# A change to a kernel

A Trainium2 kernel in raw Bass. Each change is traced through the code before it is run; then its result is given, and at the end why.

## The inputs

From the reference program:

~~~python
kernel_name = 'mk_xattn_seq_d2_seqx_r4_d86a6b'
~~~

The reference program's inputs, by name, type and shape:

~~~text
x: float32 [16, 512, 256]
ctx_1024: float32 [16, 64, 256]
itok_BxS_0_255: int32 [16, 512]
L0_xattn_gamma_q: float32 [256]
L0_xattn_gamma_kv: float32 [256]
L0_xattn_Wq: float32 [256, 256]
L0_xattn_Wk: float32 [256, 256]
L0_xattn_Wv: float32 [256, 256]
L0_xattn_Wo: float32 [256, 256]
L1_xattn_Wq: float32 [256, 256]
L1_xattn_bq: float32 [256]
L1_xattn_Wk: float32 [256, 256]
L1_xattn_bk: float32 [256]
L1_xattn_Wv: float32 [256, 256]
L1_xattn_bv: float32 [256]
L1_xattn_Wf: float32 [256, 256]
L1_xattn_bf: float32 [256]
L1_xattn_ln_gamma: float32 [256]
L1_xattn_ln_beta: float32 [256]
~~~

## The kernel

This version passes the check below. Parts that the changes do not touch are left out, as marked.

~~~python
import concourse.bass as bass
from concourse import mybir
from contextlib import ExitStack
B, T, D, K, H = 16, 512, 256, 64, 16
HD = D // H
P = 128
DC = D // P
TT = T // P
SHIFTS = 3
HPH = H // DC
EPS_RMS = 1.1920929e-07
EPS_DEN = 1e-06
LN_EPS = 1e-05
CT = B * K // P
RING = 3
C_ID, C_SEL, C_POS, C_EPS, C_END = 0, 128, 224, 225, 226
CENTRE, UP, DOWN = range(SHIFTS)
def xattn_pair(nc: bass.Bass, xT, ctx, ctxT, idx, vectors, wq0T, wk0T, wv0T, wo0T,
               wq1, wk1, wv1, wf1, bf1, ln_g, ln_b, consts, out):
    f32 = mybir.dt.float32
    f32r = mybir.dt.float32r
    i32 = mybir.dt.int32
    ALU = mybir.AluOpType
    ACT = mybir.ActivationFunctionType
    AX = mybir.AxisListType
    es = ExitStack()
    with es:
        def sb(name, shape, dt=f32):
            return es.enter_context(nc.sbuf_tensor(name, shape, dt))
        def sem(name):
            return es.enter_context(nc.semaphore(name))
# ... lines 32 to 38 left out
        lng_row = sb("lng_row", [P, D])
# ... lines 40 to 70 left out
        xp_hi = sb("xp_hi", [P, DC, T], f32r)
        xp_lo = sb("xp_lo", [P, DC, T], f32r)
# ... lines 73 to 84 left out
        xsq, q0, xpT, q1T = (bufs[:, n, :].rearrange("p (c t) -> p c t", c=DC) for n in (0, 3, 4, 5))
        zn, zo = (bufs[:, n, :].rearrange("p (j d) -> p j d", j=TT) for n in (6, 7))
        def rows(t):
            return t.rearrange("p a b -> p (a b)").rearrange("p (t d) -> p t d", d=D)
# ... lines 89 to 100 left out
        ps = es.enter_context(nc.psum_tensor("ps", [P, 8, 512], f32))
# ... lines 102 to 122 left out
            "den_ready", "dcl_ready", "rden_ready", "wn_ready", "vg_mm", "att_ready", "sum_ready", "o_mm", "oh_ready", "ol_ready"))
        xp_mm, xp_ready, xph_ready, xpl_ready, q1_mm, q1_ready, scT_mm, scT_cp, sc_mm = map(sem, (
            "xp_mm", "xp_ready", "xph_ready", "xpl_ready", "q1_mm", "q1_ready", "scT_mm", "scT_cp", "sc_mm"))
        nmax_ready, ex_ready, rsum_ready, enf_ready = map(sem, (
            "nmax_ready", "ex_ready", "rsum_ready", "enf_ready"))
        eT_mm, eT_ready, z_mm = map(sem, ("eT_mm", "eT_ready", "z_mm"))
        stats_ready, parts_ready, gap_ready, mean_ready, var_ready, rstd_ready, nbias_ready = map(sem, (
            "stats_ready", "parts_ready", "gap_ready", "mean_ready", "var_ready", "rstd_ready", "nbias_ready"))
        twice_ready = sem("twice_ready")
        kvs_zero = [sem(f"kvs_zero_{r}") for r in range(2)]
        kvs_in = [sem(f"kvs_in_{r}") for r in range(2)]
        zn_ready, zg_ready, zo_ready, out_done = map(sem, ("zn_ready", "zg_ready", "zo_ready", "out_done"))
        half_prod, half_sum, half_turn, half_oh, half_ol, half_xp_mm, half_xp, half_xph, half_xpl = map(sem, (
            "half_prod", "half_sum", "half_turn", "half_oh", "half_ol", "half_xp_mm", "half_xp", "half_xph", "half_xpl"))
        half_q1_mm, half_q1, half_scT, half_scT_cp, half_sc, half_nmax, half_ex, half_rsum, half_enf, half_eT_mm, half_eT, half_z = map(sem, (
            "half_q1_mm", "half_q1", "half_scT", "half_scT_cp", "half_sc", "half_nmax", "half_ex", "half_rsum", "half_enf", "half_eT_mm", "half_eT", "half_z"))
        fin_stats, fin_sums, fin_gap, fin_mean, fin_var, fin_pow, fin_nbias, fin_norm, fin_scaled, fin_out = map(sem, (
            "fin_stats", "fin_sums", "fin_gap", "fin_mean", "fin_var", "fin_pow", "fin_nbias", "fin_norm", "fin_scaled", "fin_out"))
        fin_centred = [sem("fin_centred_old"), sem("fin_centred_last")]
        fin_rows = [[sem(f"fin_rows_{m}_{h}") for h in range(2)] for m in range(2)]
        def out_rows(j, at=0, cols=D):
            at += (j % 2) * D
            return ps[:, 6 + j // 2, at:at + cols]
        def tile_pair(t, u):
            return t[:, 2 * u:2 * u + 2, :].rearrange("p h k -> p (h k)")
        block = es.enter_context(nc.Block())
        def steps(step):
            for s in range(1, B + 1):
                e, a, f, b, n = (i if 0 <= i < B else None for i in (s, s - 1, s - 2, s - 3, s - 4))
                step(e, a, f, b, n)
        def f32_view(t):
            return t.bitcast(f32)
        LAST = B - 1
        OLD = B - 2
        HALF_TURN, HALF_O0, HALF_Q1, HALF_SC, HALF_OUT = (0, 1), (5, 2), ((3, 0), (2, 1)), (5, 2), ((0, 3), (1, 4))
        OLD_SC = 4
        FIN_ORDER = ((0, 0), (0, 1), (1, 0), (1, 1))
        def half_rows(h):
            return slice(2 * h * P, (2 * h + 2) * P)
        def half_bank(bank):
            return ps[:, bank, :].rearrange("p (c t) -> p c t", c=DC)
        def half_out(h, i, at=0, cols=D):
            return ps[:, HALF_OUT[h][i], at:at + cols]
        def half_scores(h):
            return ps[:, HALF_SC[h], P:2 * P].rearrange("p (i n) -> p i n", n=K)
        def half_exps(h):
            return ps[:, HALF_SC[h], 0:P].rearrange("p (i n) -> p i n", n=K)
        old_scores = ps[:, OLD_SC, 2 * P:4 * P].rearrange("p (j n) -> p j n", n=K)
        old_exps_rows = ps[:, OLD_SC, 0:2 * P].rearrange("p (j n) -> p j n", n=K)
# ... lines 172 to 182 left out
        KV_BANKS = (6, 7, 4, 0, 4, 5, 2, 3)
        V1_BANKS = (4, 5, 2, 3)
        VF_BANKS = (4, 5, 4, 5)
        Q0_BANKS = (1, 5)
        TURN_BANKS = (3, 2)
# ... lines 188 to 192 left out
        def _(sp):
            def weight(dst, src, done):
                sp.dma_start(dst, src.rearrange("(c p) e -> p c e", p=P)).then_inc(done, 16)
            def context_columns(n):
                cols = slice(n * 512, (n + 1) * 512)
                sp.dma_start(ctxT_sb[:, :, cols], ctxT[:, cols].rearrange("(c p) n -> p c n", p=P)).then_inc(ctxT_in[n], 16)
            def context_rows(n):
                sp.dma_start(ctx_sb[:, 4 * n:4 * n + 4, :],
                             ctx[n * 512:(n + 1) * 512, :].rearrange("(t p) d -> p t d", p=P)).then_inc(ctx_in[n], 16)
            def load(i):
                sp.dma_start(x_ring[:, i % RING, :, :], xT[i].rearrange("(c p) t -> p c t", p=P)).then_inc(x_in, 16)
                sp.dma_start(idx_ring[:, i % RING, :], idx[i].partition_broadcast(P)).then_inc(idx_in, 16)
            def cross(t):
                sp.wait_ge(kv_hi_done, 2 * t + 2)
                sp.wait_ge(kv_lo_done, 2 * t + 2)
                sp.dma_start(f32_view(kv0[K:P, 2 * t, :, :]), f32_view(crossing[t][0:K, :, :])).then_inc(kv_in[t], 16)
                sp.dma_start(f32_view(kv0[0:K, 2 * t + 1, :, :]), f32_view(crossing[t][K:P, :, :])).then_inc(kv_in[t], 16)
            def shifted(i):
                r = i % 2
                sp.wait_ge(kvs_zero[r], 1)
                sp.wait_ge(kv_in[i // 2], 16 if i == 1 else 32)
                if i > 1:
                    sp.wait_ge(kvs_in[r], 64 * (i // 2))
# ... lines 216 to 219 left out
            def final_rows(group):
                sp.wait_ge(vf_copied, 2 * group + 2)
                for half in range(2):
                    for odd in range(2):
                        sp.dma_start(vfd[half * K:(half + 1) * K, 8 * group + odd:8 * group + 8:2, :],
                                     vfn[odd * K:(odd + 1) * K, 4 * group:4 * group + 4, :]).then_inc(vfd_in, 16)
# ... lines 226 to 281 left out
        def _(pool):
            G = nc.gpsimd
            G.memset(minus_half[:, :], -0.5).then_inc(half_set, 1)
            def clear_shifted(r):
                G.tensor_scalar(kvs[r][:, :, :, :].rearrange("p a m d -> p (a m d)"), minus_half[:, 0:1].broadcast_to([P, 4 * D]),
                                0.5, None, ALU.add).then_inc(kvs_zero[r], 1)
            pool.wait_ge(half_set, 1)
            clear_shifted(0)
            def context_scale(n):
                tiles = slice(4 * n, 4 * n + 4)
                pool.wait_ge(cms_done, 4 * n + 4)
                G.tensor_scalar(cmean[:, tiles], cms[:, tiles], 1.0 / D, EPS_RMS, ALU.mult, ALU.add).then_inc(cmean_done, 1)
                pool.wait_ge(cmean_done, n + 1)
                pool.wait_ge(half_set, 1)
                G.tensor_tensor(crs[:, tiles], cmean[:, tiles], minus_half[:, tiles], ALU.pow).then_inc(crs_done, 1)
            def split_x_lo(e):
                pool.wait_ge(xh_ready, 2 * e + 2)
                G.tensor_tensor(x_lo[:, :, :], x_ring[:, e % RING, :, :], f32_view(x_hi[:, :, :]), ALU.subtract).then_inc(xl_ready, 2)
# ... lines 300 to 305 left out
            def norm_factors(n):
                pool.wait_ge(stats_ready, n + 1)
                mean_e, m2_e, mean_o, m2_o = (stats[:, :, i] for i in (1, 2, 4, 5))
                G.tensor_tensor(mean_gap[:, :], mean_e, mean_o, ALU.subtract).then_inc(gap_ready, 1)
                G.tensor_tensor(m2_sum[:, :], m2_e, m2_o, ALU.add).then_inc(parts_ready, 1)
                pool.wait_ge(gap_ready, 2 * n + 1)
                G.tensor_tensor(gap_sq[:, :], mean_gap[:, :], mean_gap[:, :], ALU.mult).then_inc(gap_ready, 1)
                pool.wait_ge(parts_ready, n + 1)
                G.tensor_scalar(m2_part[:, :], m2_sum[:, :], 4.0 / D, 4.0 * LN_EPS, ALU.mult, ALU.add).then_inc(var_ready, 1)
                G.tensor_tensor(mean2[:, :], mean_e, mean_o, ALU.add).then_inc(mean_ready, 1)
                pool.wait_ge(gap_ready, 2 * n + 2)
                pool.wait_ge(var_ready, 2 * n + 1)
                G.tensor_tensor(var4[:, :], m2_part[:, :], gap_sq[:, :], ALU.add).then_inc(var_ready, 1)
                pool.wait_ge(mean_ready, 2 * n + 1)
                G.tensor_scalar(nmean2[:, :], mean2[:, :], -0.5, None, ALU.mult).then_inc(mean_ready, 1)
                pool.wait_ge(var_ready, 2 * n + 2)
                G.tensor_tensor(half_rstd[:, :], var4[:, :], minus_half[:, 0:TT], ALU.pow).then_inc(rstd_ready, 1)
                pool.wait_ge(rstd_ready, n + 1)
                pool.wait_ge(mean_ready, 2 * n + 2)
                G.tensor_tensor(nbias[:, :], nmean2[:, :], half_rstd[:, :], ALU.mult).then_inc(nbias_ready, 1)
            def scale_rows(n):
                pool.wait_ge(zn_ready, 2 * n + 2)
                if n == 0:
                    pool.wait_ge(ln_in, 16 * 2)
                    G.tensor_tensor(lng_twice[:, :], lng_row[:, :], lng_row[:, :], ALU.add).then_inc(twice_ready, 1)
                    pool.wait_ge(twice_ready, 1)
                else:
                    pool.wait_ge(out_done, 16 * n)
                G.tensor_tensor(zo, zn, lng_twice[:, :].unsqueeze(1).broadcast_to([P, TT, D]), ALU.mult).then_inc(zg_ready, 1)
                pool.wait_ge(zg_ready, n + 1)
                G.tensor_tensor(zo, zo, lnb_row[:, :].unsqueeze(1).broadcast_to([P, TT, D]), ALU.add).then_inc(zo_ready, 1)
            def write_rows(n):
                pool.wait_ge(zo_ready, n + 1)
                pool.dma_start(out[n].rearrange("(j p) d -> p j d", p=P), zo).then_inc(out_done, 16)
            def step(e, a, f, b, n):
                if n is not None:
                    norm_factors(n)
                    scale_rows(n)
                if e is not None and e > 1:
                    split_x_lo(e)
                if n is not None:
                    write_rows(n)
            steps(step)
            def half_remainder(h):
                pool.wait_ge(half_xph, h + 1)
                G.tensor_tensor(x_lo[:, :, half_rows(h)], xpT_last[:, :, half_rows(h)], f32_view(x_hi[:, :, half_rows(h)]),
                                ALU.subtract).then_inc(half_xpl, 1)
            def old_remainder():
                for g in (1, 0):
                    pool.wait_ge(xph_ready, 2 * OLD + (2 - g))
                    G.tensor_tensor(xp_lo[:, g, :], xpT[:, g, :], f32_view(xp_hi[:, g, :]), ALU.subtract).then_inc(xpl_ready, 1)
            def final_power(m):
                pool.wait_ge(fin_var, m + 1)
                G.tensor_tensor(fin_rstd_t[:, m, :], fin_var_t[:, m, :], minus_half[:, 0:TT], ALU.pow).then_inc(fin_pow, 1)
            def final_bias(m):
                pool.wait_ge(fin_pow, m + 1)
                pool.wait_ge(fin_mean, m + 1)
                G.tensor_tensor(fin_nbias_t[:, :], fin_nmean_t[:, m, :], fin_rstd_t[:, m, :], ALU.mult).then_inc(fin_nbias, 1)
            def final_gamma(m, h):
                rows_of = fin_rows_t[m][:, 2 * h:2 * h + 2, :]
                pool.wait_ge(fin_norm, h + 1)
                G.tensor_tensor(rows_of, rows_of, lng_row[:, :].unsqueeze(1).broadcast_to([P, 2, D]), ALU.mult).then_inc(fin_scaled, 1)
            def final_beta(m, h, k):
                rows_of = fin_rows_t[m][:, 2 * h:2 * h + 2, :]
                pool.wait_ge(fin_scaled, k + 1)
                G.tensor_tensor(rows_of, rows_of, lnb_row[:, :].unsqueeze(1).broadcast_to([P, 2, D]), ALU.add).then_inc(fin_rows[m][h], 1)
            norm_factors(OLD - 1)
            old_remainder()
            scale_rows(OLD - 1)
            write_rows(OLD - 1)
            half_remainder(1)
            final_power(0)
            final_bias(0)
            final_gamma(0, 0)
            final_power(1)
            final_beta(0, 0, 0)
            pool.wait_ge(out_done, 16 * (B - 2))
        @block.tensor
        def _(pe):
            mm = nc.tensor.matmul
            def keys1(n, e):
                i = 2 * n + e
                for c in range(DC):
                    last = mm(ps[:, K1_BANKS[i], :], raw["k1"][:, c, e * P:(e + 1) * P], ctxT_sb[:, c, n * 512:(n + 1) * 512],
                              start=(c == 0), stop=(c == DC - 1))
                last.then_inc(k1_mm, 1)
            def product(o, hi, lo, m_hi, m_lo, start, stop, done=None):
                mm(o, hi, m_hi, start=start, stop=False)
                mm(o, lo, m_hi, start=False, stop=False)
                last = mm(o, hi, m_lo, start=False, stop=stop)
                if stop and done is not None:
                    last.then_inc(done, 1)
                return last
# ... lines 399 to 410 left out
            def values1(n, e):
                cols = slice(e * P, (e + 1) * P)
                for c in range(DC):
                    product(ps[:, V1_BANKS[2 * n + e], :], v1_hi[:, c, cols], v1_lo[:, c, cols], ct_hi[n][:, c, :], ct_lo[n][:, c, :],
                            c == 0, c == DC - 1, v1_mm)
            def final_values(pair):
                for t in (2 * pair, 2 * pair + 1):
                    for c in range(DC):
                        last = mm(ps[:, VF_BANKS[pair], (t % 2) * D:(t % 2 + 1) * D], v1T[:, c, t * P:(t + 1) * P], wf_raw[:, c, :],
                                  start=(c == 0), stop=(c == DC - 1))
                last.then_inc(vf_mm, 1)
            def weight(name, c, e):
                return (t[name][:, c, e * P:(e + 1) * P] for t in (w_hi, w_lo))
            def shift_rows(i, s, m):
                return kv0[:, i, m, :] if s == CENTRE else kvs[i % 2][:, s - UP, m, :]
            def picked_keys(a, s, bank0):
                for g in range(DC):
                    i = mm(ps[:, bank0 + g, :], shift_rows(a, s, 0)[:, g * P:(g + 1) * P], onehot[:, a % 2, :], start=True, stop=True)
                i.then_inc(kg_mm, 1)
            def picked_values(f, s, bank0):
                for j in range(TT):
                    i = mm(ps[:, bank0 + j // 2, (j % 2) * D:(j % 2 + 1) * D], onehot[:, f % 2, j * P:(j + 1) * P],
                           shift_rows(f, s, 1),
                           start=True, stop=True)
                i.then_inc(vg_mm, 1)
            def centre_keys(a):
                pe.wait_ge(onehot_ready, a + 1)
                if a == 0:
                    pe.wait_ge(kv_first, 16)
                else:
                    pe.wait_ge(kv_in[a // 2], 16 if a == 1 else 32)
                picked_keys(a, CENTRE, 2)
            def up_keys(a):
                pe.wait_ge(kvs_in[a % 2], 64 * (a // 2 + 1))
                picked_keys(a, UP, 6)
            def queries0(a, e):
                for c in range(DC):
                    product(ps[:, Q0_BANKS[e], :], *weight("q0", c, e), x_hi[:, c, :], x_lo[:, c, :], c == 0, c == DC - 1, q0_mm)
            def head_sums(a):
                pe.wait_ge(qk_ready, 3 * a + 3)
                pe.wait_ge(xsq_ready, a + 1)
                for g in range(DC):
                    for s in range(SHIFTS + 1):
                        i = mm(ps[32 * s:32 * s + 32, 0, :], sum_sel[:, g if s < SHIFTS else 2, :],
                               qk[:, s, g, :] if s < SHIFTS else xsq[:, g, :], start=(g == 0), stop=(g == DC - 1))
                i.then_inc(s_mm, 1)
# ... lines 457 to 491 left out
            def step(e, a, f, b, n):
# ... lines 493 to 565 left out
                def queries1(i):
                    for c in (1, 0):
                        if i == 0:
                            pe.wait_ge(xph_ready, 2 * b + (2 - c))
                            pe.wait_ge(xpl_ready, 2 * b + (2 - c))
                        product(ps[:, Q1_BANKS[i], :], *weight("q1", c, i), xp_hi[:, c, :], xp_lo[:, c, :], c == 1, c == 0, q1_mm)
# ... lines 572 to 597 left out
                if b is not None:
# ... lines 599 to 606 left out
                    else:
                        pe.wait_ge(zn_ready, 2 * n + 2)
                    for j in range(TT):
                        for c in range(DC):
# ... lines 611 to 621 left out
            def old_turn():
                pe.wait_ge(sum_ready, 2 * OLD + 2)
                for g in range(DC):
                    for j in range(TT):
                        i = nc.tensor.transpose(ps[:, TURN_BANKS[g], j * P:(j + 1) * P], att[:, 0, j, g * P:(g + 1) * P], ident)
                    i.then_inc(o_mm, 1)
            def last_weights():
                pe.wait_ge(s_cp, LAST + 1)
                for j in range(TT):
                    i = nc.tensor.transpose(ps[:, 0, j * P:(j + 1) * P], s_sb[:, j * P:(j + 1) * P], ident)
                i.then_inc(sT_mm, 1)
            def exps_transposed(n, bank):
                pe.wait_ge(enf_ready, n + 1)
                for pair in range(2):
                    i = nc.tensor.transpose(ps[:, bank, (2 + pair) * P:(3 + pair) * P], tile_pair(enf, pair), ident)
                i.then_inc(eT_mm, 1)
            def output(n, rows_out):
                pe.wait_ge(eT_ready, n + 1)
                for u in range(2):
                    for h in range(2):
                        half = slice(h * K, (h + 1) * K)
                        i = mm(rows_out(2 * h + u), eT[half, u, :], vfd[half, n, :], start=False, stop=True, skip_group_check=True)
                i.then_inc(z_mm, 1)
            def old_project():
                pe.wait_ge(oh_ready, 2 * OLD + 2)
                pe.wait_ge(ol_ready, 2 * OLD + 2)
                for i in (1, 0):
                    for c in range(DC):
                        product(ps[:, O0_BANKS[i], :], *weight("o0", c, i), o_hi[:, c, :], o_lo[:, c, :], c == 0, c == DC - 1, xp_mm)
            def old_queries(i):
                for c in (1, 0):
                    pe.wait_ge(xpl_ready, 2 * OLD + (2 - c))
                    product(ps[:, Q1_BANKS[i], :], *weight("q1", c, i), xp_hi[:, c, :], xp_lo[:, c, :], c == 1, c == 0, q1_mm)
            def old_score():
                for c in range(DC):
                    pe.wait_ge(q1_ready, 2 * OLD + c + 1)
                    for h in range(2):
                        i = mm(ps[h * K:(h + 1) * K, OLD_SC, 0:2 * P], k1T[:, c, OLD * K:(OLD + 1) * K],
                               q1T[:, c, 2 * h * P:(2 * h + 2) * P], start=(c == 0), stop=(c == DC - 1))
                i.then_inc(scT_mm, 1)
            def old_back():
                for j in range(TT):
                    for c in range(DC):
                        mm(out_rows(j, c * P, P), xpT[:, c, j * P:(j + 1) * P], ident,
                           is_transpose=True, start=(j % 2 == 0 and c == 0), stop=False, skip_group_check=True)
            def old_score_rows():
                pe.wait_ge(scT_cp, OLD + 1)
                for u in range(2):
                    i = nc.tensor.transpose(ps[:, OLD_SC, (2 + u) * P:(3 + u) * P], scT[:, u * P:(u + 1) * P], ident)
                i.then_inc(sc_mm, 1)
            def half_transposes(h):
                pe.wait_ge(half_sum, h + 1)
                for g in range(DC):
                    for i in range(2):
                        t = nc.tensor.transpose(ps[:, HALF_TURN[h], (2 * g + i) * P:(2 * g + i + 1) * P],
                                                att[:, 0, 2 * h + i, g * P:(g + 1) * P], ident)
                t.then_inc(half_turn, 1)
            def half_high(name, outs, hi, h, shared):
                for i in range(DC):
                    for c in range(DC):
                        w_high, w_low = weight(name, c, i)
                        mm(outs[i], w_high, hi[:, c, half_rows(h)], start=(c == 0 and not (shared and i)), stop=False, skip_group_check=True)
                        mm(outs[i], w_low, hi[:, c, half_rows(h)], start=False, stop=False, skip_group_check=True)
            def half_low(name, outs, lo, h, done):
                for i in range(DC):
                    for c in range(DC):
                        w_high, w_low = weight(name, c, i)
                        t = mm(outs[i], w_high, lo[:, c, half_rows(h)], start=False, stop=(c == DC - 1), skip_group_check=True)
                    t.then_inc(done, 1)
            def projected(h):
                return [ps[:, HALF_O0[h], i * 2 * P:(i + 1) * 2 * P] for i in range(DC)]
            def queried(h):
                return [ps[:, HALF_Q1[h][i], 0:2 * P] for i in range(DC)]
            def half_project_high(h):
                pe.wait_ge(half_oh, h + 1)
                half_high("o0", projected(h), o_hi, h, True)
            def half_project_low(h):
                pe.wait_ge(half_ol, h + 1)
                half_low("o0", projected(h), o_lo, h, half_xp_mm)
            def half_queries_high(h):
                pe.wait_ge(half_xph, h + 1)
                pe.wait_ge(half_ol, h + 1)
                half_high("q1", queried(h), x_hi, h, False)
            def half_queries_low(h):
                pe.wait_ge(half_xpl, h + 1)
                half_low("q1", queried(h), x_lo, h, half_q1_mm)
            def half_score(h):
                pe.wait_ge(half_q1, 2 * h + 2)
                for c in range(DC):
                    for i in range(2):
                        t = mm(ps[i * K:(i + 1) * K, HALF_SC[h], 0:P], k1T[:, c, LAST * K:(LAST + 1) * K],
                               q1T_last[:, c, (2 * h + i) * P:(2 * h + i + 1) * P], start=(c == 0), stop=(c == DC - 1))
                t.then_inc(half_scT, 1)
            def half_back(h):
                if h == 0:
                    pe.wait_ge(zn_ready, 2 * (OLD - 1) + 2)
                for i in range(2):
                    for c in range(DC):
                        mm(half_out(h, i, c * P, P), xpT_last[:, c, (2 * h + i) * P:(2 * h + i + 1) * P], ident,
                           is_transpose=True, start=(c == 0), stop=False, skip_group_check=True)
            def half_score_rows(h):
                pe.wait_ge(half_scT_cp, h + 1)
                nc.tensor.transpose(ps[:, HALF_SC[h], P:2 * P], scT_last[:, h, :], ident).then_inc(half_sc, 1)
            def half_exps_transposed(h):
                pe.wait_ge(half_enf, h + 1)
                nc.tensor.transpose(ps[:, HALF_SC[h], 2 * P:3 * P], tile_pair(enf_last, h), ident).then_inc(half_eT_mm, 1)
            def half_output(h):
                pe.wait_ge(half_eT, h + 1)
                for i in range(2):
                    keys = slice(i * K, (i + 1) * K)
                    t = mm(half_out(h, i), eT_last[keys, h, :], vfd[keys, LAST, :], start=False, stop=True, skip_group_check=True)
                t.then_inc(half_z, 1)
            old_turn()
            last_weights()
            exps_transposed(OLD - 1, 4)
            output(OLD - 1, out_rows)
            picked_values(LAST, UP, 4)
            old_project()
            pe.wait_ge(wn_ready, LAST + 1)
            picked_values(LAST, DOWN, 0)
            pe.wait_ge(xp_ready, 2 * OLD + 2)
            picked_values(LAST, CENTRE, 2)
            pe.wait_ge(att_ready, 3 * LAST + 1)
            old_queries(0)
            old_queries(1)
            half_transposes(0)
            half_transposes(1)
            old_score()
            half_project_high(0)
            old_score_rows()
            half_project_low(0)
            half_project_high(1)
            half_project_low(1)
            half_queries_high(0)
            half_queries_low(0)
            half_queries_high(1)
            half_queries_low(1)
            pe.wait_ge(zn_ready, 2 * (OLD - 1) + 2)
            old_back()
            half_score(0)
            exps_transposed(OLD, OLD_SC)
            half_score(1)
            half_score_rows(0)
            output(OLD, out_rows)
            half_score_rows(1)
            half_back(0)
            half_back(1)
            half_exps_transposed(0)
            half_exps_transposed(1)
            half_output(0)
            half_output(1)
        @block.scalar
        def _(act):
            A = nc.scalar.activation
            act.dma_start(raw["k1"], wk1.rearrange("(c p) e -> p c e", p=P)).then_inc(wk1_in, 16)
            act.dma_start(vec[:, :, :], vectors).then_inc(vec_in, 16)
            act.dma_start(raw["v0"], wv0T.rearrange("(c p) e -> p c e", p=P)).then_inc(wkv_in, 16)
            act.dma_start(raw["q0"], wq0T.rearrange("(c p) e -> p c e", p=P)).then_inc(wq0_in, 16)
            act.wait_ge(half_set, 1)
            A(warm[:, 4:5], minus_half[:, 0:1], ACT.Gelu)
            def split_context(n):
                act.wait_ge(ctxT_in[n], 16)
                A(ct_hi[n][:, :, :], ctxT_sb[:, :, n * 512:(n + 1) * 512], ACT.Copy).then_inc(ct_hi_ready, 1)
            def context_squares(n):
                act.wait_ge(ctx_in[n], 16)
                for t in range(4 * n, 4 * n + 4):
                    if t:
                        act.wait_ge(cms_done, t)
                    A(scT[:, :], ctx_sb[:, t, :], ACT.Square, accum_out=cms[:, t:t + 1]).then_inc(cms_done, 1)
            def copy_keys1(n, e):
                act.wait_ge(k1_mm, 2 * n + e + 1)
                if n == 0 and e == 0:
                    act.wait_ge(vec_in, 16)
                A(k1T[:, e, n * 512:(n + 1) * 512], ps[:, K1_BANKS[2 * n + e], :], ACT.Gelu,
                  bias=vec[:, 3, e:e + 1]).then_inc(k1_copied, 1)
            def copy_values1(n, e):
                act.wait_ge(v1_mm, 2 * n + e + 1)
                A(v1T[:, e, n * 512:(n + 1) * 512], ps[:, V1_BANKS[2 * n + e], :], ACT.Gelu,
                  bias=vec[:, 4, e:e + 1]).then_inc(v1_copied, 1)
# ... lines 801 to 813 left out
            def split_x_hi(e):
                act.wait_ge(x_in, 16 * e + 16)
                if e > 0:
                    act.wait_ge(q0_mm, 2 * e)
                A(x_hi[:, :, :], x_ring[:, e % RING, :, :], ACT.Copy).then_inc(xh_ready, 2)
            def copy_q0(a, g):
                act.wait_ge(q0_mm, 2 * a + g + 1)
                A(q0[:, g, :], ps[:, Q0_BANKS[g], :], ACT.Copy).then_inc(q0_cp, 1)
            def square_x(a):
                if a > 0:
                    act.wait_ge(s_mm, a)
                A(xsq, x_ring[:, a % RING, :, :], ACT.Square).then_inc(xsq_ready, 1)
# ... lines 826 to 905 left out
            def table(function, k):
                A(warm[:, k:k + 1], minus_half[:, 0:1], function)
            def exps(n, rows_in, rows_out, tiles):
                act.wait_ge(nmax_ready, n + 1)
                for j in tiles:
                    A(rows_out[:, j, :], rows_in[:, j, :], ACT.Exp, bias=nmax[:, j:j + 1],
                      accum_out=ssum[:, j:j + 1]).then_inc(ex_ready, 1)
            def old_round():
                for g in range(DC):
                    act.wait_ge(o_mm, 2 * OLD + g + 1)
                    A(o_hi[:, g, :], ps[:, TURN_BANKS[g], :], ACT.Copy).then_inc(oh_ready, 1)
            def last_sums():
                act.wait_ge(s_mm, LAST + 1)
                A(s_sb[:, :], ps[:, 0, :], ACT.Relu, bias=den_eps).then_inc(s_cp, 1)
            def last_squares():
                act.wait_ge(sT_mm, LAST + 1)
                by_row = w.rearrange("p s j h -> p j s h")
                A(by_row, by_row, ACT.Square).then_inc(w_ready, 1)
            def copy_exps(n, bank):
                act.wait_ge(eT_mm, n + 1)
                A(eT[:, :, :].rearrange("p a t -> p (a t)"), ps[:, bank, 2 * P:4 * P], ACT.Copy).then_inc(eT_ready, 1)
            def normalise_rows(n):
                act.wait_ge(nbias_ready, n + 1)
                act.wait_ge(zg_ready, n)
                for j in range(TT):
                    i = A(zn[:, j, :], out_rows(j), ACT.Identity, bias=nbias[:, j:j + 1], scale=half_rstd[:, j:j + 1])
                i.then_inc(zn_ready, 2)
            def old_round_queries():
                for g in (1, 0):
                    act.wait_ge(xp_ready, 2 * OLD + (2 - g))
                    A(xp_hi[:, g, :], xpT[:, g, :], ACT.Copy).then_inc(xph_ready, 1)
            def old_gelu(i):
                act.wait_ge(q1_mm, 2 * OLD + i + 1)
                A(q1T[:, i, :], ps[:, Q1_BANKS[i], :], ACT.Gelu, bias=vec[:, 2, i:i + 1]).then_inc(q1_ready, 1)
            def old_scores_copy():
                act.wait_ge(scT_mm, OLD + 1)
                A(scT[:, :], ps[:, OLD_SC, 0:2 * P], ACT.Copy).then_inc(scT_cp, 1)
            def half_round(h):
                act.wait_ge(half_turn, h + 1)
                A(o_hi[:, :, half_rows(h)], half_bank(HALF_TURN[h]), ACT.Copy).then_inc(half_oh, 1)
            def half_round_queries(h):
                act.wait_ge(half_xp, h + 1)
                A(x_hi[:, :, half_rows(h)], xpT_last[:, :, half_rows(h)], ACT.Copy).then_inc(half_xph, 1)
            def half_gelu(h):
                for e in range(DC):
                    act.wait_ge(half_q1_mm, 2 * h + e + 1)
                    A(q1T_last[:, e, half_rows(h)], ps[:, HALF_Q1[h][e], 0:2 * P], ACT.Gelu, bias=vec[:, 2, e:e + 1]).then_inc(half_q1, 1)
            def half_exp(h):
                act.wait_ge(half_nmax, h + 1)
                for i in range(2):
                    j = 2 * h + i
                    A(half_exps(h)[:, i, :], half_scores(h)[:, i, :], ACT.Exp, bias=nmax_last[:, j:j + 1],
                      accum_out=ssum_last[:, j:j + 1]).then_inc(half_ex, 1)
            def half_copy_exps(h):
                act.wait_ge(half_eT_mm, h + 1)
                A(eT_last[:, h, :], ps[:, HALF_SC[h], 2 * P:3 * P], ACT.Copy).then_inc(half_eT, 1)
            def final_normalise(m, h):
                act.wait_ge(fin_nbias, 1)
                for i in range(2):
                    j = 2 * h + i
                    last = A(fin_rows_t[m][:, j, :], out_rows(j), ACT.Identity, bias=fin_nbias_t[:, j:j + 1], scale=fin_rstd_t[:, m, j:j + 1])
                last.then_inc(fin_norm, 1)
# ... lines 968 to 995 left out
        def _(dve):
            V = nc.vector
            def context_remainder(n):
                dve.wait_ge(ct_hi_ready, n + 1)
                V.tensor_tensor(ct_lo[n][:, :, :], ctxT_sb[:, :, n * 512:(n + 1) * 512], f32_view(ct_hi[n][:, :, :]),
                                ALU.subtract).then_inc(ct_lo_ready, 1)
            def keys_values_remainder(t):
                dve.wait_ge(kv_hi_done, 2 * t + 2)
                for odd, hi, dst in ((0, kv0[0:K, 2 * t, :, :], crossing[t][0:K, :, :]),
                                     (1, crossing[t][K:P, :, :], kv0[K:P, 2 * t + 1, :, :])):
                    half = slice(odd * K, (odd + 1) * K)
                    V.scalar_tensor_tensor(dst.rearrange("p m d -> p (m d)"), ps[half, KV_BANKS[t], :], crs[half, t:t + 1],
                                           f32_view(hi).rearrange("p m d -> p (m d)"), ALU.mult, ALU.subtract).then_inc(kv_lo_done, 1)
# ... lines 1009 to 1028 left out
            def copy_final_values(pair):
                tiles = slice(2 * pair, 2 * pair + 2)
                dve.wait_ge(vf_mm, pair + 1)
                if pair == 0:
                    dve.wait_ge(wf1_in, 16 * 2)
                V.tensor_tensor(vfn[:, tiles, :], ps[:, VF_BANKS[pair], :].rearrange("p (t d) -> p t d", d=D),
                                bf_row[:, :].unsqueeze(1).broadcast_to([P, 2, D]), ALU.add).then_inc(vf_copied, 1)
            def build_onehot(a):
                dve.wait_ge(idx_in, 16 * a + 16)
                if a > 1:
                    dve.wait_ge(vg_mm, 3 * (a - 1))
                V.tensor_scalar(onehot[:, a % 2, :], idx_ring[:, a % RING, :], pos, None, ALU.is_equal).then_inc(onehot_ready, 1)
            def multiply_keys(a, s, bank0):
                if s == CENTRE:
                    dve.wait_ge(q0_cp, 2 * a + 2)
                    if a > 0:
                        dve.wait_ge(s_mm, a)
                dve.wait_ge(kg_mm, 3 * a + s + 1)
                V.tensor_tensor(qk[:, s, :, :], ps[:, bank0:bank0 + 2, :], q0, ALU.mult).then_inc(qk_ready, 1)
            def picked(bank0):
                return ps[:, bank0:bank0 + 2, :]
            def att_flat(i):
                return att[:, i, :, :].rearrange("p (a j) d -> p a (j d)", a=2)
            def attend(f, i, s, bank0, dst):
                dve.wait_ge(vg_mm, 3 * f + i + 1)
                V.tensor_tensor(dst.rearrange("p a (h d) -> p (a h) d", d=HD),
                                picked(bank0).rearrange("p a (h d) -> p (a h) d", d=HD),
                                wn[:, s, :, :].rearrange("p j h -> p (j h)").unsqueeze(2).broadcast_to([P, TT * H, HD]),
                                ALU.mult).then_inc(att_ready, 1)
# ... lines 1058 to 1073 left out
            def step(e, a, f, b, n):
# ... lines 1075 to 1127 left out
                if f == 0:
# ... lines 1129 to 1131 left out
                    for i, name in enumerate(("o0", "q1")):
                        V.tensor_copy(w_hi[name][:, :, :], raw[name]).then_inc(w1_hi_ready, 1)
                        dve.wait_ge(w1_hi_ready, i + 1)
                        V.tensor_tensor(w_lo[name][:, :, :], raw[name], f32_view(w_hi[name][:, :, :]), ALU.subtract).then_inc(w1_ready, 1)
                if a is not None and f is not None:
                    multiply_keys(a, CENTRE, 2)
# ... lines 1138 to 1147 left out
            def old_sum():
                dve.wait_ge(att_ready, 3 * OLD + 3)
                dve.wait_ge(sum_ready, 2 * OLD + 1)
                V.tensor_tensor(att_flat(0), picked(2), att_flat(1), ALU.add).then_inc(sum_ready, 1)
            def old_exps(n, exps_of):
                dve.wait_ge(ex_ready, TT * (n + 1))
                V.reciprocal(rsum[:, :], ssum[:, :]).then_inc(rsum_ready, 1)
                dve.wait_ge(rsum_ready, n + 1)
                dve.wait_ge(eT_mm, n)
                V.tensor_tensor(enf[:, :, :], exps_of, rsum[:, :].unsqueeze(2).broadcast_to([P, TT, K]), ALU.mult).then_inc(enf_ready, 1)
            def old_remainder(g):
                dve.wait_ge(oh_ready, 2 * OLD + g + 1)
                V.tensor_tensor(o_lo[:, g, :], ps[:, TURN_BANKS[g], :], f32_view(o_hi[:, g, :]), ALU.subtract).then_inc(ol_ready, 1)
            def last_weights():
                dve.wait_ge(w_ready, LAST + 1)
                V.tensor_reduce(den[:, :, :], w.rearrange("p s j h -> p j h s"), AX.X, ALU.add).then_inc(den_ready, 1)
                dve.wait_ge(den_ready, LAST + 1)
                V.tensor_tensor(dcl[:, :, :], den[:, :, :], den_floor.broadcast_to([P, TT, H]), ALU.max).then_inc(dcl_ready, 1)
                dve.wait_ge(dcl_ready, LAST + 1)
                V.reciprocal(rden[:, :, :], dcl[:, :, :]).then_inc(rden_ready, 1)
                dve.wait_ge(rden_ready, LAST + 1)
                V.tensor_tensor(wn[:, :, :, :], w, rden[:, :, :].unsqueeze(1).broadcast_to([P, SHIFTS, TT, H]), ALU.mult).then_inc(wn_ready, 1)
            def last_first():
                dve.wait_ge(wn_ready, LAST + 1)
                dve.wait_ge(o_mm, 2 * OLD + 2)
                attend(LAST, 0, UP, 4, att_flat(0))
            def last_second():
                attend(LAST, 1, DOWN, 0, picked(0))
                dve.wait_ge(att_ready, 3 * LAST + 2)
                dve.wait_ge(sum_ready, 2 * OLD + 2)
                V.tensor_tensor(att_flat(1), picked(0), att_flat(0), ALU.add).then_inc(sum_ready, 1)
            def half_third(h):
                dve.wait_ge(vg_mm, 3 * LAST + 3)
                V.tensor_tensor(ps[:, 2 + h, :].rearrange("p (x d) -> p x d", d=HD), ps[:, 2 + h, :].rearrange("p (x d) -> p x d", d=HD),
                                wn[:, CENTRE, 2 * h:2 * h + 2, :].rearrange("p j h -> p (j h)").unsqueeze(2).broadcast_to([P, 2 * H, HD]),
                                ALU.mult).then_inc(half_prod, 1)
                dve.wait_ge(half_prod, h + 1)
                dve.wait_ge(sum_ready, 2 * LAST + 1)
                V.tensor_tensor(att_flat(0)[:, h, :], ps[:, 2 + h, :], att_flat(1)[:, h, :], ALU.add).then_inc(half_sum, 1)
            def half_query_round(h):
                dve.wait_ge(half_xp, h + 1)
                V.tensor_copy(x_hi[:, :, half_rows(h)], xpT_last[:, :, half_rows(h)]).then_inc(half_xph, 1)
            def final_gamma(h):
                pair = slice(2 * h, 2 * h + 2)
                dve.wait_ge(fin_norm, h + 1)
                V.tensor_tensor(fin_rows_t[0][:, pair, :], fin_rows_t[0][:, pair, :],
                                lng_row[:, :].unsqueeze(1).broadcast_to([P, 2, D]), ALU.mult).then_inc(fin_scaled, 1)
            def final_beta(h, k):
                pair = slice(2 * h, 2 * h + 2)
                dve.wait_ge(fin_scaled, k + 1)
                V.tensor_tensor(fin_rows_t[0][:, pair, :], fin_rows_t[0][:, pair, :],
                                lnb_row[:, :].unsqueeze(1).broadcast_to([P, 2, D]), ALU.add).then_inc(fin_rows[0][h], 1)
            def older_stats(n, tiles):
                dve.wait_ge(z_mm, n + 1)
                for j in tiles:
                    i = V.bn_stats(stats[:, j, :], out_rows(j))
                if j == TT - 1:
                    i.then_inc(stats_ready, 1)
            def old_residual(g):
                dve.wait_ge(xp_mm, 2 * OLD + (2 - g))
                V.tensor_tensor(xpT[:, g, :], ps[:, O0_BANKS[g], :], x_ring[:, OLD % RING, g, :], ALU.add).then_inc(xp_ready, 1)
            def half_remainder(h):
                dve.wait_ge(half_oh, h + 1)
                V.tensor_tensor(o_lo[:, :, half_rows(h)], half_bank(HALF_TURN[h]), f32_view(o_hi[:, :, half_rows(h)]),
                                ALU.subtract).then_inc(half_ol, 1)
            def half_residual(h):
                dve.wait_ge(half_xp_mm, 2 * h + 2)
                V.tensor_tensor(xpT_last[:, :, half_rows(h)], half_bank(HALF_O0[h]), x_ring[:, LAST % RING, :, half_rows(h)],
                                ALU.add).then_inc(half_xp, 1)
            def half_query_remainder(h):
                dve.wait_ge(half_xph, h + 1)
                V.tensor_tensor(x_lo[:, :, half_rows(h)], xpT_last[:, :, half_rows(h)], f32_view(x_hi[:, :, half_rows(h)]),
                                ALU.subtract).then_inc(half_xpl, 1)
            def old_maxima():
                dve.wait_ge(sc_mm, OLD + 1)
                V.tensor_reduce(nmax[:, :], old_scores, AX.X, ALU.max, negate=True).then_inc(nmax_ready, 1)
            def copy_exps(n):
                dve.wait_ge(eT_mm, n + 1)
                V.tensor_copy(eT[:, :, :].rearrange("p a t -> p (a t)"), ps[:, OLD_SC, 2 * P:4 * P]).then_inc(eT_ready, 1)
            def half_scores_move(h):
                dve.wait_ge(half_scT, h + 1)
                V.tensor_copy(scT_last[:, h, :], ps[:, HALF_SC[h], 0:P]).then_inc(half_scT_cp, 1)
            def half_maxima(h):
                dve.wait_ge(half_sc, h + 1)
                V.tensor_reduce(nmax_last[:, 2 * h:2 * h + 2], half_scores(h), AX.X, ALU.max, negate=True).then_inc(half_nmax, 1)
            def half_exp_weights(h):
                cols = slice(2 * h, 2 * h + 2)
                dve.wait_ge(half_ex, 2 * h + 2)
                V.reciprocal(rsum_last[:, cols], ssum_last[:, cols]).then_inc(half_rsum, 1)
                dve.wait_ge(half_rsum, h + 1)
                V.tensor_tensor(enf_last[:, cols, :], half_exps(h), rsum_last[:, cols].unsqueeze(2).broadcast_to([P, 2, K]),
                                ALU.mult).then_inc(half_enf, 1)
            def final_stats(m, h):
                if m == 0:
                    dve.wait_ge(z_mm, OLD + 1)
                else:
                    dve.wait_ge(half_z, h + 1)
                for i in range(2):
                    last = V.bn_stats(fin_stats_t[:, m, 2 * h + i, :], out_rows(2 * h + i) if m == 0 else half_out(h, i))
                last.then_inc(fin_stats, 1)
            def final_parts(k, m):
                mean_e, m2_e, mean_o, m2_o = (fin_stats_t[:, m, :, i] for i in (1, 2, 4, 5))
                gap, total, nsum, nmean, gsq, var = (t[:, m, :] for t in (fin_gap_t, fin_sum_t, fin_nsum_t, fin_nmean_t, fin_gsq_t, fin_var_t))
                dve.wait_ge(fin_stats, 2 * k + 2)
                V.tensor_tensor(gap, mean_e, mean_o, ALU.subtract).then_inc(fin_gap, 1)
                V.scalar_tensor_tensor(total, m2_e, D * LN_EPS, m2_o, ALU.add, ALU.add).then_inc(fin_sums, 1)
                V.scalar_tensor_tensor(nsum, mean_e, -1.0, mean_o, ALU.mult, ALU.subtract).then_inc(fin_sums, 1)
                dve.wait_ge(fin_gap, 2 * k + 1)
                V.scalar_tensor_tensor(gsq, gap, 0.25, gap, ALU.mult, ALU.mult).then_inc(fin_gap, 1)
                dve.wait_ge(fin_sums, 2 * k + 2)
                V.tensor_scalar(nmean, nsum, 0.5, None, ALU.mult).then_inc(fin_mean, 1)
                dve.wait_ge(fin_gap, 2 * k + 2)
                V.scalar_tensor_tensor(var, total, 1.0 / D, gsq, ALU.mult, ALU.add).then_inc(fin_var, 1)
            def final_centred(m, h):
                dve.wait_ge(fin_mean, m + 1)
                dve.wait_ge(ln_in, 16 * 2)
                for i in range(2):
# ... lines 1265 to 1268 left out
            def final_scaled(m, h, k):
                dve.wait_ge(fin_pow, m + 1)
                dve.wait_ge(fin_centred[m], k + 1)
                for i in range(2):
                    j = 2 * h + i
                    last = V.scalar_tensor_tensor(fin_rows_t[m][:, j, :], fin_rows_t[m][:, j, :], fin_rstd_t[:, m, j:j + 1],
                                                  lnb_row[:, :], ALU.mult, ALU.add)
                last.then_inc(fin_rows[m][h], 1)
            old_sum()
            old_exps(OLD - 1, ex)
            old_remainder(0)
            old_remainder(1)
            last_weights()
            older_stats(OLD - 1, range(TT))
            last_first()
            old_residual(1)
            old_residual(0)
            last_second()
            half_third(0)
            half_third(1)
            half_remainder(0)
            half_remainder(1)
            old_maxima()
            half_residual(0)
            half_query_remainder(0)
            half_residual(1)
            half_query_round(1)
            old_exps(OLD, old_exps_rows)
            copy_exps(OLD)
            half_scores_move(0)
            half_scores_move(1)
            half_maxima(0)
            half_maxima(1)
            half_exp_weights(0)
            half_exp_weights(1)
            final_stats(0, 0)
            final_stats(0, 1)
            final_parts(0, 0)
            final_stats(1, 0)
            final_stats(1, 1)
            final_parts(1, 1)
            final_centred(1, 0)
            final_centred(1, 1)
            final_scaled(1, 0, 0)
            final_scaled(1, 1, 1)
            final_gamma(1)
            final_beta(1, 1)
def shape_constants():
    import numpy as np
    c = np.zeros((P, C_END), np.float32)
    r = np.arange(P)
    c[r, C_ID + r] = 1.0
    for g in range(DC):
        c[r, C_SEL + 32 * g + HPH * g + r // HD] = 1.0
    c[:, C_SEL + 64] = 16.0 * EPS_DEN / D
    c[:, C_POS] = r % K
    c[96, C_EPS] = 16.0 * EPS_DEN * EPS_RMS
    return c
def kernel(**inputs):
# ... lines 1328 to 1344 left out
    args = [nc.dram_tensor(k, v.shape, mybir.dt.from_np(v.dtype), kind="ExternalInput").ap() for k, v in arrays.items()]
    args.append(nc.dram_tensor("out", (B, T, D), mybir.dt.float32, kind="ExternalOutput").ap())
# ... lines 1347 to 1350 left out
~~~

## The check

Each version is built for the chip and then run in the instruction-level simulator with its race detector on. The run must end, and the outputs must be finite and agree with the reference within bounds. A version can fail by a data race, a semaphore race, a deadlock, NaN or inf, wrong values, a read of memory that it has not written, or a refusal by the build. The simulator fills memory that was never written with NaN and refuses most reads of bytes that still belong to an earlier tile. The race detector takes semaphore waits and drains, with what follows from them, as order. Queue order serves between TensorE's matmuls and transposes, except in the row-tile case below; on another engine it does not order a compute instruction's write after an earlier compute instruction's read, whatever the distance. It also counts as data races, when nothing orders them, two engines on one PSUM bank and 32-partition quadrant, reads included; two matmuls from different row tiles of one tiling mode into one bank and quadrant; and two Pool instructions in which different Q7 cores both read or both write the same 16 partitions, the cores being counted from each operand's start partition. A wait on an engine's compute instruction covers its earlier compute instructions. Most reads of SBUF or PSUM bytes last written under another tensor's name are refused, padding included.

## Change 1, to the kernel above

~~~diff
--- before.py
+++ after.py
@@ -132,8 +132,8 @@
         kvs_zero = [sem(f"kvs_zero_{r}") for r in range(2)]
         kvs_in = [sem(f"kvs_in_{r}") for r in range(2)]
         zn_ready, zg_ready, zo_ready, out_done = map(sem, ("zn_ready", "zg_ready", "zo_ready", "out_done"))
-        half_prod, half_sum, half_turn, half_oh, half_ol, half_xp_mm, half_xp, half_xph, half_xpl = map(sem, (
-            "half_prod", "half_sum", "half_turn", "half_oh", "half_ol", "half_xp_mm", "half_xp", "half_xph", "half_xpl"))
+        xpl_first, xpl_second, half_prod, half_sum, half_turn, half_oh, half_ol, half_xp_mm, half_xp, half_xph, half_xpl = map(sem, (
+            "xpl_first", "xpl_second", "half_prod", "half_sum", "half_turn", "half_oh", "half_ol", "half_xp_mm", "half_xp", "half_xph", "half_xpl"))
         half_q1_mm, half_q1, half_scT, half_scT_cp, half_sc, half_nmax, half_ex, half_rsum, half_enf, half_eT_mm, half_eT, half_z = map(sem, (
             "half_q1_mm", "half_q1", "half_scT", "half_scT_cp", "half_sc", "half_nmax", "half_ex", "half_rsum", "half_enf", "half_eT_mm", "half_eT", "half_z"))
         fin_stats, fin_sums, fin_gap, fin_mean, fin_var, fin_pow, fin_nbias, fin_norm, fin_scaled, fin_out = map(sem, (
@@ -156,7 +156,7 @@
         OLD = B - 2
         HALF_TURN, HALF_O0, HALF_Q1, HALF_SC, HALF_OUT = (0, 1), (5, 2), ((3, 0), (2, 1)), (5, 2), ((0, 3), (1, 4))
         OLD_SC = 4
-        FIN_ORDER = ((0, 0), (0, 1), (1, 0), (1, 1))
+        FIN_ORDER = ((1, 0), (1, 1), (0, 0), (0, 1))
         def half_rows(h):
             return slice(2 * h * P, (2 * h + 2) * P)
         def half_bank(bank):
@@ -350,10 +350,9 @@
                 pool.wait_ge(half_xph, h + 1)
                 G.tensor_tensor(x_lo[:, :, half_rows(h)], xpT_last[:, :, half_rows(h)], f32_view(x_hi[:, :, half_rows(h)]),
                                 ALU.subtract).then_inc(half_xpl, 1)
-            def old_remainder():
-                for g in (1, 0):
-                    pool.wait_ge(xph_ready, 2 * OLD + (2 - g))
-                    G.tensor_tensor(xp_lo[:, g, :], xpT[:, g, :], f32_view(xp_hi[:, g, :]), ALU.subtract).then_inc(xpl_ready, 1)
+            def old_remainder(g):
+                pool.wait_ge(xph_ready, 2 * OLD + (2 - g))
+                G.tensor_tensor(xp_lo[:, g, :], xpT[:, g, :], f32_view(xp_hi[:, g, :]), ALU.subtract).then_inc(xpl_second, 1)
             def final_power(m):
                 pool.wait_ge(fin_var, m + 1)
                 G.tensor_tensor(fin_rstd_t[:, m, :], fin_var_t[:, m, :], minus_half[:, 0:TT], ALU.pow).then_inc(fin_pow, 1)
@@ -370,14 +369,14 @@
                 pool.wait_ge(fin_scaled, k + 1)
                 G.tensor_tensor(rows_of, rows_of, lnb_row[:, :].unsqueeze(1).broadcast_to([P, 2, D]), ALU.add).then_inc(fin_rows[m][h], 1)
             norm_factors(OLD - 1)
-            old_remainder()
+            old_remainder(0)
             scale_rows(OLD - 1)
             write_rows(OLD - 1)
             half_remainder(1)
             final_power(0)
             final_bias(0)
+            final_power(1)
             final_gamma(0, 0)
-            final_power(1)
             final_beta(0, 0, 0)
             pool.wait_ge(out_done, 16 * (B - 2))
         @block.tensor
@@ -650,7 +649,7 @@
                         product(ps[:, O0_BANKS[i], :], *weight("o0", c, i), o_hi[:, c, :], o_lo[:, c, :], c == 0, c == DC - 1, xp_mm)
             def old_queries(i):
                 for c in (1, 0):
-                    pe.wait_ge(xpl_ready, 2 * OLD + (2 - c))
+                    pe.wait_ge(xpl_first if c else xpl_second, 1)
                     product(ps[:, Q1_BANKS[i], :], *weight("q1", c, i), xp_hi[:, c, :], xp_lo[:, c, :], c == 1, c == 0, q1_mm)
             def old_score():
                 for c in range(DC):
@@ -744,9 +743,11 @@
             pe.wait_ge(att_ready, 3 * LAST + 1)
             old_queries(0)
             old_queries(1)
+            pe.wait_ge(zn_ready, 2 * (OLD - 1) + 2)
+            old_back()
             half_transposes(0)
+            old_score()
             half_transposes(1)
-            old_score()
             half_project_high(0)
             old_score_rows()
             half_project_low(0)
@@ -755,20 +756,18 @@
             half_queries_high(0)
             half_queries_low(0)
             half_queries_high(1)
+            half_score(0)
             half_queries_low(1)
-            pe.wait_ge(zn_ready, 2 * (OLD - 1) + 2)
-            old_back()
-            half_score(0)
+            half_score_rows(0)
             exps_transposed(OLD, OLD_SC)
             half_score(1)
-            half_score_rows(0)
             output(OLD, out_rows)
             half_score_rows(1)
             half_back(0)
+            half_exps_transposed(0)
             half_back(1)
-            half_exps_transposed(0)
+            half_output(0)
             half_exps_transposed(1)
-            half_output(0)
             half_output(1)
         @block.scalar
         def _(act):
@@ -1184,6 +1183,9 @@
                 dve.wait_ge(half_prod, h + 1)
                 dve.wait_ge(sum_ready, 2 * LAST + 1)
                 V.tensor_tensor(att_flat(0)[:, h, :], ps[:, 2 + h, :], att_flat(1)[:, h, :], ALU.add).then_inc(half_sum, 1)
+            def old_query_remainder(g):
+                dve.wait_ge(xph_ready, 2 * OLD + (2 - g))
+                V.tensor_tensor(xp_lo[:, g, :], xpT[:, g, :], f32_view(xp_hi[:, g, :]), ALU.subtract).then_inc(xpl_first, 1)
             def half_query_round(h):
                 dve.wait_ge(half_xp, h + 1)
                 V.tensor_copy(x_hi[:, :, half_rows(h)], xpT_last[:, :, half_rows(h)]).then_inc(half_xph, 1)
@@ -1283,6 +1285,7 @@
             last_first()
             old_residual(1)
             old_residual(0)
+            old_query_remainder(1)
             last_second()
             half_third(0)
             half_third(1)
@@ -1294,14 +1297,14 @@
             half_residual(1)
             half_query_round(1)
             old_exps(OLD, old_exps_rows)
+            half_scores_move(0)
+            half_maxima(0)
             copy_exps(OLD)
-            half_scores_move(0)
             half_scores_move(1)
-            half_maxima(0)
             half_maxima(1)
             half_exp_weights(0)
+            final_stats(0, 0)
             half_exp_weights(1)
-            final_stats(0, 0)
             final_stats(0, 1)
             final_parts(0, 0)
             final_stats(1, 0)
~~~

### Trace

1. The diff in order.
   - Semaphores `xpl_first` and `xpl_second` are added.
   - `FIN_ORDER` now puts m = 1 first.
   - Pool `old_remainder(g)` does one g and increments `xpl_second`; it is called with g = 0.
   - Pool's tail issues `final_power(1)` before `final_gamma(0, 0)` instead of after it.
   - PE `old_queries` waits on the two new semaphores.
   - PE moves `old_back` (banks 6, 7), `old_score` (bank 4), `half_score(0)` and `half_score_rows(0)` (bank 5) earlier, and interleaves the last `half_back`, `half_exps_transposed` and `half_output` calls.
   - DVE gains `old_query_remainder(g)`, called with g = 1, writing `xp_lo[:, 1, :]`.
   - DVE reorders `half_scores_move(0)`, `half_maxima(0)`, `copy_exps(OLD)`, `half_exp_weights(1)` and `final_stats(0, 0)`.

2. The new semaphores: does each wait have one source? `xpl_first` gets one increment, from DVE with g = 1, and `xpl_second` gets one, from Pool with g = 0. `pe.wait_ge(xpl_first if c else xpl_second, 1)` matches c = 1 and c = 0. The printed step-loop wait on `xpl_ready` belongs to `queries1`, with b at most B - 3 = 13, so no printed wait needs the OLD counts 29 and 30 any more.

3. `old_query_remainder(1)` waits `xph_ready` >= 29. ACT raises that after `xp_ready` 29, which DVE's own `old_residual(1)` supplies earlier in its queue. The operands are SBUF `xpT`, `xp_hi` and `xp_lo`, legal for DVE. Could PE still be reading the old `xp_lo`? `old_residual(1)` waits `xp_mm` 29, from a PE product issued after `queries1(13)`; PE matmuls complete in program order, by the Trainium skill's TensorE page. The overwrite is ordered. The Pool half, g = 0, has the same chain through count 30.

4. `old_back` moved: is bank 6 or 7 still being read? `zn_ready` >= 2*13+2 = 28 comes after ACT's `normalise_rows(13)`, which waited `nbias_ready` 14, hence `stats_ready` 14 and DVE's reads. `xpT` was covered by `pe.wait_ge(xp_ready, 2 * OLD + 2)`. Could the earlier wait block? Pool `norm_factors(13)` needs only `older_stats(13)`, behind PE's `output(13)`, all issued before. Pool's `old_remainder(0)` precedes `scale_rows(13)`, and `zn_ready` does not need that. ACT's call order is left out, so its place for `normalise_rows` is not guessed.

5. `old_score` before `half_transposes(1)`: bank 4 was read by `last_first`, covered by `att_ready` 46, and after that by `old_gelu(0)`, covered by `old_score`'s own wait for `q1_ready` 29. The `q1_ready` waits travel with it, so `half_transposes(1)` on bank 1 now runs behind more waits, not fewer.

6. `half_score(0)` before `half_queries_low(1)`: it writes bank 5, columns 0:128. The last readers there were the `half_residual(0)` read of `projected(0)`, covered because `half_queries_high(0)` waited `half_xph`. Its `half_q1` >= 2 needs ACT's two gelus after `half_queries_low(0)`, already issued. `half_queries_low(1)` uses banks 2 and 1, so no bank is shared.

7. `half_score_rows(0)` now precedes `exps_transposed(OLD)`. It waits `half_scT_cp` 1, and DVE issues `half_scores_move(0)` right after `old_exps(OLD)`. Does DVE block? `old_exps(OLD)` waits `ex_ready` 60, whose scores came from `old_score_rows`, earlier on PE. `half_maxima(0)` then waits `half_sc` 1, given by this very transpose. `copy_exps(OLD)` waits `eT_mm` 15, issued by PE next, after `enf_ready` 15. `half_scores_move(1)` waits `half_scT` 2, from `half_score(1)` before `output(OLD)`. No cycle appears.

8. PE's end. `half_back(0)` writes banks 0 and 3, whose gelu reads are covered by `half_q1` 2. `half_back(1)` writes banks 1 and 4: bank 1 is covered by `half_q1` 4, bank 4 by `eT_ready` 15 in `output(OLD)`. `half_exps_transposed(0)` waits `half_enf` 1, which follows `half_ex` 2, so bank 5 is idle. `half_output(0)` waits `half_eT` 1, whose source transpose is now issued before it. On DVE, `final_stats(0, 0)` before `half_exp_weights(1)` waits `z_mm` 15, from `output(OLD)`, earlier on PE. These moves close.

9. `FIN_ORDER` only reorders its consumer, which is left out. All four `fin_rows` semaphores still get their producers from the printed calls.

10. Pool's tail is now `final_power(0)`, `final_bias(0)`, `final_power(1)`, `final_gamma(0, 0)`, `final_beta(0, 0, 0)`. `fin_scaled` has two incrementers: Pool `final_gamma(0, 0)`, after `fin_norm` 1, and DVE `final_gamma(1)`, after `fin_norm` 2. Pool's beta waits `pool.wait_ge(fin_scaled, k + 1)` with k = 0, that is >= 1. DVE's beta waits >= 2. Can DVE's increment satisfy Pool's wait?

11. Under the old order: DVE's `final_scaled(1, ...)` runs `dve.wait_ge(fin_pow, m + 1)`, i.e. 2, and the second increment came from `final_power(1)`, queued behind `final_gamma(0, 0)`. By the check's rule that wait covered the earlier Pool gamma, so DVE's increment was always the second.

12. Under the new order: `final_power(1)`, which raises `fin_pow` to 2, is issued before `final_gamma(0, 0)`. DVE can proceed through both `final_scaled` calls to `final_gamma(1)`. Its remaining wait, `fin_norm` 2, is raised by ACT `final_normalise`, whose printed wait is `fin_nbias` 1, from `final_bias(0)`, also ahead of the gamma. The `fin_centred` waits belong to m = 1; the increment in `final_centred` is partly left out, but its printed waits are `fin_mean` and `ln_in`. No printed line makes DVE's increment follow Pool's gamma.

13. Consequence: the value 1 in `fin_scaled` can come from Pool or DVE. If DVE is first, Pool's beta passes its wait while its own gamma on `fin_rows_t[0][:, 0:2, :]` may be unfinished. The underlying data hazard is secondary: the broken order is the ambiguous wait itself. The likely timing, with Pool's gamma finishing earlier, does not create the order.

14. Weighing: the PSUM moves and new semaphores close on printed waits. ACT's hidden order leaves a smaller chance of deadlock at the earlier `zn_ready` wait. The expected first failure is a semaphore race on `fin_scaled`, since moving `final_power(1)` ahead of the gamma removed the one edge ordering its two increments.

Verdict before the run: it fails with a semaphore race (chance of passing: 8 in 100).

### Result

The version failed with a semaphore race.

~~~text
SemaphoreRace: Pool (I-742) waits for semaphore $234 fin_scaled >= 1, which can be met by Pool (I-740) (incremented it to 1) and also by DVE (I-4626) (incremented it to 2): on hardware the wait may pass after either.
~~~

## Trying a fix

Steps 10 to 13 found this fault: Pool's beta (I-742) waits for `fin_scaled` >= 1, and Pool's gamma (I-740) or DVE's (I-4626) can meet it. Each engine needs its own count. A second semaphore supplies that and keeps `final_power(1)` early.

~~~diff
--- before.py
+++ after.py
@@ -140,4 +140,5 @@
             "fin_stats", "fin_sums", "fin_gap", "fin_mean", "fin_var", "fin_pow", "fin_nbias", "fin_norm", "fin_scaled", "fin_out"))
         fin_centred = [sem("fin_centred_old"), sem("fin_centred_last")]
+        fin_scaled_dve = sem("fin_scaled_dve")
         fin_rows = [[sem(f"fin_rows_{m}_{h}") for h in range(2)] for m in range(2)]
         def out_rows(j, at=0, cols=D):
@@ -1194,8 +1195,8 @@
                 dve.wait_ge(fin_norm, h + 1)
                 V.tensor_tensor(fin_rows_t[0][:, pair, :], fin_rows_t[0][:, pair, :],
-                                lng_row[:, :].unsqueeze(1).broadcast_to([P, 2, D]), ALU.mult).then_inc(fin_scaled, 1)
+                                lng_row[:, :].unsqueeze(1).broadcast_to([P, 2, D]), ALU.mult).then_inc(fin_scaled_dve, 1)
             def final_beta(h, k):
                 pair = slice(2 * h, 2 * h + 2)
-                dve.wait_ge(fin_scaled, k + 1)
+                dve.wait_ge(fin_scaled_dve, k + 1)
                 V.tensor_tensor(fin_rows_t[0][:, pair, :], fin_rows_t[0][:, pair, :],
                                 lnb_row[:, :].unsqueeze(1).broadcast_to([P, 2, D]), ALU.add).then_inc(fin_rows[0][h], 1)
@@ -1316,5 +1317,5 @@
             final_scaled(1, 1, 1)
             final_gamma(1)
-            final_beta(1, 1)
+            final_beta(1, 0)
 def shape_constants():
     import numpy as np
~~~

Pool's beta now counts only Pool's gamma, and DVE's beta waits for 1 on `fin_scaled_dve`, raised only by DVE's gamma. The two engines work on rows 0:2 and 2:4 of `fin_rows_t[0]`, so they need no mutual order. One semaphore more should fit, as `fin_scaled` is $234 and few are declared after it. What remains is a left-out wait for `fin_scaled` 2, or a second fault among the PE moves that the first one hid; both look unlikely. Chance of passing: 86 in 100.

The patched version passed the check.

The run confirms that the split count removes the `fin_scaled` ambiguity and that no second fault shows in the check; the patched version was not run on a chip. It cures the fault without adding order and gives up nothing of the change, only one more semaphore. "Each engine needs its own count" is too strong: `final_power(1)` behind `final_gamma(0, 0)` also served, at the cost of that move. The doubt about a left-out wait is settled by the pass.

## Why change 1 failed

The rule is the check's: an increment that a wait for at least a count did not count is safe when ordered after the wait, or after the increments that the wait counted. Here DVE's increment was ordered after neither. Before the change, DVE's wait for `fin_pow` 2 covered Pool's earlier gamma, so DVE's increment came second.

On a chip a DVE-first increment would let Pool's beta pass with its own gamma unfinished. Both cover the same partitions from the same start, and the Trainium skill's GPSIMD page warns only of partitions another core wrote, so harm is unclear (not run).

The trace in hindsight. Steps 10 to 12 decided it, and they hold. The numbers recount: `zn_ready` 28, `att_ready` 46, `ex_ready` 60, `xph_ready` 29 and 30, `fin_pow` 2.

Step 13's guess that Pool's gamma finishes earlier agrees with the message, where Pool raised the value to 1. The doubt in steps 4 and 14 about ACT's left-out order at the earlier `zn_ready` wait is settled for the simulator: the patched version ran to its end with that wait in place. Step 12 rested partly on the left-out body of `final_centred` and on ACT's left-out call order; the first result bears it out.

To carry over. When an instruction moves ahead of another on its queue and its semaphore carried order to a second engine, look for a counter that both engines increment, and check whether the lower wait can now be met by either.
